# A change to a kernel

A Trainium2 kernel in raw Bass for eight cores. Each change is traced through the code before it is run; then its result is given, and at the end why.

## The inputs

From the reference program:

~~~python
kernel_name = 'mk_recurrent_d1_jaxref_1024_2796e7'
def setup_inputs(seed: int = 0):
    np.random.seed(seed)
    _w = jnp.asarray
    def _L0_attn_setup():
        import jax, jax.numpy as jnp
        import numpy as np
        PALACE_N = 64
        PALACE_BLOCK = 8
        def _palace_base():
            pid = jnp.arange(PALACE_N) // PALACE_BLOCK
            intra = pid[:, None] == pid[None, :]
            return jnp.where(intra, 1.0, 0.5).astype(jnp.float32)
        def _get_mask(T, inter_palace_weight):
            base = _palace_base()
            ii = jnp.arange(T) % PALACE_N
            base_T = base[ii[:, None], ii[None, :]]
            intra = (base_T == 1.0).astype(jnp.float32)
            inter = (base_T < 1.0).astype(jnp.float32)
            return intra + jax.nn.sigmoid(inter_palace_weight) * inter
        key = jax.random.key(seed)
        ks = jax.random.split(key, 5)
        B, T, D = (4, 2048, 1024)
        x = jax.random.normal(ks[0], (B, T, D), dtype=jnp.float32)
        s = 1.0 / np.sqrt(D)
        Wq = jax.random.normal(ks[1], (D, D), dtype=jnp.float32) * s
        Wk = jax.random.normal(ks[2], (D, D), dtype=jnp.float32) * s
        Wv = jax.random.normal(ks[3], (D, D), dtype=jnp.float32) * s
        inter_palace_weight = jnp.float32(0.1)
        return {'x': x, 'Wq': Wq, 'Wk': Wk, 'Wv': Wv, 'inter_palace_weight': inter_palace_weight}
    _L0_attn_in = _L0_attn_setup()
    def _L0_ffn_setup():
        import jax, jax.numpy as jnp
        import numpy as np
        EPS = 1e-05
        def _quantize(W):
            gamma = jnp.mean(jnp.abs(W))
            return jnp.clip(jnp.round(W / (gamma + EPS)), -1.0, 1.0)
        key = jax.random.key(seed)
        k_x, k_w1, k_b1, k_w2, k_b2 = jax.random.split(key, 5)
        n_embd = 1024
        d_ff = 4 * n_embd
        B, S = (4, 4096)
        bound1 = 1.0 / np.sqrt(n_embd)
        bound2 = 1.0 / np.sqrt(d_ff)
        x = jax.random.normal(k_x, (B, S, n_embd), dtype=jnp.float32)
        W1 = jax.random.uniform(k_w1, (d_ff, n_embd), jnp.float32, -bound1, bound1)
        b1 = jax.random.uniform(k_b1, (d_ff,), jnp.float32, -bound1, bound1)
        W2 = jax.random.uniform(k_w2, (n_embd, d_ff), jnp.float32, -bound2, bound2)
        b2 = jax.random.uniform(k_b2, (n_embd,), jnp.float32, -bound2, bound2)
        return {'x': x, 'W1': W1, 'b1': b1, 'W2': W2, 'b2': b2}
    _L0_ffn_in = _L0_ffn_setup()
    _d = {
        "L0_attn_x": _L0_attn_in["x"],
        "L0_attn_Wq": _L0_attn_in["Wq"],
        "L0_attn_Wk": _L0_attn_in["Wk"],
        "L0_attn_Wv": _L0_attn_in["Wv"],
        "L0_attn_inter_palace_weight": _L0_attn_in["inter_palace_weight"],
        "L0_ffn_W1": _L0_ffn_in["W1"],
        "L0_ffn_b1": _L0_ffn_in["b1"],
        "L0_ffn_W2": _L0_ffn_in["W2"],
        "L0_ffn_b2": _L0_ffn_in["b2"],
    }
    _x0 = _d["L0_attn_x"]
    _d["L0_attn_x"] = jax.random.normal(jax.random.fold_in(jax.random.key(seed), 1), (8, 2048, 1024), dtype=_x0.dtype)
    del _x0
    return _d
~~~

## The kernel

This version passes the check below. Parts that the changes do not touch are left out, as marked.

~~~python
import contextlib
import numpy as np
import concourse.bass as bass
import concourse.mybir as mybir
from concourse.bass_utils import run_bass_kernel_spmd
F32 = mybir.dt.float32
BF16 = mybir.dt.bfloat16
AF = mybir.ActivationFunctionType
ALU = mybir.AluOpType
AX = mybir.AxisListType
T, D, F = 2048, 1024, 4096
H, HD = 16, 64
HP = H // 2
DC = D // 128
KC = T // 128
TS = T // 512
NQ = 4
FCQ = F // NQ // 128
NITP = HP * TS
NGR = NITP * KC // 2
# ... lines 21 to 39 stand in the diff
        slot[8 * i - 3] = ("Q", i)
# ... lines 41 to 49 stand in the diff
    for g in free:
        if vs:
            slot[g] = vs.pop(0)
# ... lines 53 to 92 stand in the diff
def build_nc():
    nc = bass.Bass("TRN2", target_bir_lowering=False)
    xP = nc.dram_tensor("xP", [T, D], F32, kind="ExternalInput").ap()
    xT = nc.dram_tensor("xT", [D, T], F32, kind="ExternalInput").ap()
# ... lines 97 to 101 left out
    b1d = nc.dram_tensor("b1r", [128, F // 128], F32, kind="ExternalInput").ap()
    b2d = nc.dram_tensor("b2r", [128, DC], F32, kind="ExternalInput").ap()
    ipwd = nc.dram_tensor("ipw", [128, 1], F32, kind="ExternalInput").ap()
    idd = nc.dram_tensor("ident", [128, 128], BF16, kind="ExternalInput").ap()
    outT = nc.dram_tensor("outT", [D, T], F32, kind="ExternalOutput").ap()
# ... lines 107 to 115 stand in the diff
    o_att = o
    qb = [at(o + 2048 * i, 1024, BF16) for i in range(2)]
# ... lines 118 to 125 stand in the diff
    un = [at(o + 1024 * i, 512, BF16) for i in range(2)]
# ... lines 127 to 133 stand in the diff
    assert o_att + 2048 * (ER + 4) <= o
    o_y = o
    y = at(o, DC * T, BF16)
    o += 2 * DC * T
# ... lines 138 to 140 left out
    gam = [at(o_y + 8192 * i, 2048, F32) for i in range(GR)]
    wv = [at(o_h + 20480, DC * 512, BF16), at(o_y + 8192 * GR, DC * 512, BF16)]
    xs = [at(o_h + 4096 * i, 1024, F32) for i in range(XR)]
    xh = [at(o_h + 16384 + 2048 * i, 1024, BF16) for i in range(2)]
    stg = [at(o + 4096 * i, 1024, F32) for i in range(SR)]
# ... lines 146 to 161 stand in the diff
    o += 192
    onesf = at(o, 128, F32)
    o += 512
    ipwt, sge, sgp, sig, epsT = [at(o + 32 * i, 1, F32) for i in range(5)]
    o += 160
    bst = [at(o + 64 * i, 12, F32) for i in range(2)]
    o += 128
    bmv = [at(o + 32 * i, 2, F32) for i in range(2)]
# ... lines 170 to 188 stand in the diff
    d_id, d_b1, d_b2, d_ipw = sem("d_id"), sem("d_b1"), sem("d_b2"), sem("d_ipw")
    d_x = [sem(f"d_x{i}") for i in range(XR)]
    d_wv = [sem(f"d_wv{i}") for i in range(2)]
# ... lines 192 to 207 stand in the diff
        if on_v:
            e.wait_ge(v_u, max(on_v))
        if on_a:
            e.wait_ge(a_u, max(on_a))
    def sync_program(e):
        for tc in range(KC):
# ... lines 214 to 216 left out
            if tc == 0:
                e.dma_start(out=ident[:], in_=idd[:]).then_inc(d_id, 16)
            if tc == XR - 1:
                e.dma_start(out=ipwt[:], in_=ipwd[:]).then_inc(d_ipw, 16)
                e.dma_start(out=b1r[:], in_=b1d[:]).then_inc(d_b1, 16)
                e.dma_start(out=b2r[:], in_=b2d[:]).then_inc(d_b2, 16)
        for kind, i in STAGE:
            if kind == "gam":
                src = (w1d if i < NGAM else w2d)[256 * (i % NGAM):256 * (i % NGAM + 1), :]
                if i >= GR:
                    e.wait_ge(v_gam, i - GR + 1)
                e.dma_start(out=gam[i % GR][:], in_=src.rearrange("(b p) n -> p b n", p=128)
                            ).then_inc(d_gam[i % GR], 16)
            else:
                qi, j = i // 16, i % 16
                row = (qi * 8 + j % 8) * 128
                if i >= SR:
                    e.wait_ge(v_qz, i - SR + 1)
# ... lines 235 to 241 stand in the diff
        e.dma_start(out=wq[:], in_=wqd[0:128, :]).then_inc(d_wq, 16)
        e.wait_ge(v_xh, KC - 4)
        e.dma_start(out=wv[1][:], in_=wvd[128:256, :]).then_inc(d_wv[1], 16)
        for hp in range(1, HP):
            e.wait_ge(p_u, U_OF[("K", hp - 1, TS - 1)] + 1)
# ... lines 247 to 319 stand in the diff
                e.wait_ge(a_xn, tc - 1)
            for c in range(DC):
                mm = e.transpose(PSh[:, 1024 * (tc % 2) + 128 * c:1024 * (tc % 2) + 128 * (c + 1)],
                                 xh[tc % 2][:, c * 128:(c + 1) * 128], ident[:])
            mm.then_inc(p_tr, 1)
        def v_first(tc):
            e.wait_ge(a_xn, tc + 1)
            if tc >= 2:
                e.wait_ge(a_v, tc - 1)
            for c in range(DC):
                mm = e.matmul(bank(2 + tc % 2), xn[:, c * T + tc * 128:c * T + (tc + 1) * 128],
                              wv[0][:, c * 512:(c + 1) * 512], start=(c == 0), stop=(c == DC - 1))
            mm.then_inc(p_v, 1)
        e.wait_ge(d_id, 16)
        for tc in range(KC):
            transposes(tc)
            if tc == 1:
                e.wait_ge(d_wv[0], 16)
            if tc >= 1:
                v_first(tc - 1)
            if tc >= 4 and tc % 4 == 0:
                unit(("K", 0, tc // 4 - 1))
                if tc == 4:
# ... lines 343 to 405 stand in the diff
            e.wait_ge(p_tr, tc + 1)
            e.activation(out=xn.rearrange("p (c t) -> p c t", c=DC)[:, :, tc * 128:(tc + 1) * 128],
                         in_=PSh[:, 1024 * (tc % 2):1024 * (tc % 2 + 1)].rearrange("p (c t) -> p c t", c=DC),
# ... lines 409 to 417 stand in the diff
                         bias=epsT[:, 0:1]).then_inc(a_lnv, 1)
            e.wait_ge(a_lnv, tc + 1)
            if tc >= 2:
                e.wait_ge(v_xh, tc - 1)
            e.activation(out=rsd[tc % 2][:], in_=lnv[tc % 2][:], func=AF.Exp, scale=-0.5).then_inc(a_rs, 1)
# ... lines 423 to 426 left out
            if tc == XR:
                e.wait_ge(d_ipw, 16)
                e.activation(out=sge[:], in_=ipwt[:], func=AF.Exp, scale=-1.0).then_inc(a_sg, 1)
# ... lines 430 to 457 stand in the diff
        def send(n):
            dc, ts = LASTF2[n][2], LASTF2[n][3]
# ... lines 460 to 472 stand in the diff
                if n >= 2:
# ... lines 474 to 480 stand in the diff
            send(n)
        for i in range(ER):
# ... lines 483 to 489 stand in the diff
            for i in range(2):
                e.bn_stats(out=bst[tc % 2][:, 6 * i:6 * i + 6],
                           in_=xs[tc % XR][:, 512 * i:512 * i + 512]).then_inc(v_st, 1)
# ... lines 493 to 496 left out
        def normalise(tc):
            e.wait_ge(a_rs, tc + 1)
            e.wait_ge(v_mv, tc + 1)
            if tc >= 2:
                e.wait_ge(p_tr, tc - 1)
            e.tensor_scalar(out=xh[tc % 2][:], in0=xs[tc % XR][:], scalar1=bmv[tc % 2][:, 0:1],
# ... lines 503 to 526 stand in the diff
                                op0=ALU.mult, op1=ALU.add).then_inc(v_u, 1)
                e.wait_ge(v_u, EV_AT[u])
                e.tensor_single_scalar(out=thrn[k][:], in_=thr[k][:], scalar=-1.0, op=ALU.mult).then_inc(v_thr, 1)
            elif u[0] == "F1":
                qi, fc, ts = u[1], u[2], u[3]
                if F_OF[u] == 0:
                    e.wait_ge(d_b1, 16)
                e.tensor_scalar(out=h[:, fc * T + ts * 512:fc * T + (ts + 1) * 512], in0=src,
                                scalar1=b1r[:, qi * FCQ + fc:qi * FCQ + fc + 1], scalar2=0.0,
                                op0=ALU.add, op1=ALU.max).then_inc(v_u, 1)
            else:
                qi, dc, ts = u[1], u[2], u[3]
                yt = y[:, dc * T + ts * 512:dc * T + (ts + 1) * 512]
                if qi == 0:
                    if (dc, ts) == (0, 0):
                        e.wait_ge(d_b2, 16)
                    e.tensor_single_scalar(out=yt, in_=src, scalar=b2r[:, dc:dc + 1], op=ALU.add).then_inc(v_u, 1)
                else:
# ... lines 545 to 579 stand in the diff
            dc, ts = LASTF2[n][2], LASTF2[n][3]
            e.wait_ge(a_u, EV_AT[LASTF2[n]])
            if n == 0:
                e.wait_ge(v_s, NITP)
            if n >= 3:
                e.wait_ge(v_o, n - 2)
# ... lines 586 to 596 stand in the diff
                stats(tc + 1)
            normalise(tc)
            if tc == XR + 1:
                e.wait_ge(a_sg, 1)
                e.tensor_single_scalar(out=sgp[:], in_=sge[:], scalar=1.0, op=ALU.add).then_inc(v_sg, 1)
                e.wait_ge(v_sg, 1)
                e.reciprocal(out=sig[:], in_=sgp[:]).then_inc(v_sg, 1)
            if tc >= 6 and tc % 4 == 2:
                out_of_psum(("K", 0, tc // 4 - 1))
# ... lines 606 to 628 stand in the diff
                n = LASTF2.index(u)
# ... lines 630 to 637 stand in the diff
        block.scalar(scalar_program)
        block.vector(vector_program)
# ... lines 640 to 646 left out
def _prep_inputs(x, Wq, Wk, Wv, ipw, W1, b1, W2, b2):
# ... lines 648 to 655 left out
    b1r = np.ascontiguousarray(np.asarray(b1, dtype=np.float32).reshape(F // 128, 128).T)
    b2r = np.ascontiguousarray(np.asarray(b2, dtype=np.float32).reshape(D // 128, 128).T)
    ipw_ = np.full((128, 1), np.asarray(ipw, dtype=np.float32).reshape(()), dtype=np.float32)
    ident = np.eye(128, dtype=ml_dtypes.bfloat16)
# ... lines 660 to 678 left out
~~~

## The check

Each version is built for the chip and then run in the instruction-level simulator with its race detector on. The run must end, and the outputs must be finite and agree with the reference within bounds. A version can fail by a data race, a semaphore race, a deadlock, NaN or inf, wrong values, a read of memory that it has not written, or a refusal by the build. The simulator fills memory that was never written with NaN and refuses most reads of bytes that still belong to an earlier tile.

## Change 1, to the kernel above

~~~diff
--- before.py
+++ after.py
@@ -21,19 +21,21 @@
 NGAM = F * D // (128 * 2048)
 ARENA = 206816
 XR = 4
-PR = 4
+PR = 3
+AR = 6
 QR = 4
 SR = 3
 GR = 3
 ER = 8
+RR = 24
 PRE = [("K", 0, 0), ("Q", 0), ("K", 0, 1), ("K", 0, 2), ("K", 0, 3)]
 FFN = []
 for _q in range(NQ):
     FFN += [("F1", _q, fc, ts) for fc in range(FCQ) for ts in range(TS)]
     FFN += [("F2", _q, dc, ts) for dc in range(DC) for ts in range(TS)]
 F_OF = {u: i for i, u in enumerate(FFN)}
-THR_SLOT = (30, 58)
-FFN_FROM = 32
+THR_AT = (20, 56)
+FFN_FROM = 25
 def build_slots():
     slot = [None] * NGR
     for i in range(1, NITP):
@@ -41,9 +43,6 @@
     for hp in range(1, HP):
         for ts, back in enumerate((16, 13, 10, 7)):
             slot[32 * hp - back] = ("K", hp, ts)
-    for k in range(2):
-        assert slot[THR_SLOT[k]] is None
-        slot[THR_SLOT[k]] = ("THR", k)
     free = [g for g in range(NGR) if slot[g] is None]
     vs = [("V", tc) for tc in range(KC)]
     fs = list(FFN)
@@ -53,40 +52,75 @@
         elif g >= FFN_FROM:
             slot[g] = fs.pop(0)
     return slot, fs
+def den_at(g):
+    return g // 8 - 1 if g >= 10 and g % 8 == 2 else None
 SLOT, TAIL = build_slots()
-UNITS = PRE + [u for u in SLOT if u is not None] + TAIL
+RING = list(PRE)
+for _g in range(NGR):
+    if den_at(_g) is not None:
+        RING.append(("D", den_at(_g)))
+    if _g in THR_AT:
+        RING.append(("THR", THR_AT.index(_g)))
+    if SLOT[_g] is not None:
+        RING.append(SLOT[_g])
+UNITS = [u for u in RING if u[0] != "D"] + TAIL
 NPRE = len(PRE)
-NATT = len(UNITS) - len(TAIL)
 U_OF = {u: i for i, u in enumerate(UNITS)}
 LASTF2 = [("F2", NQ - 1, dc, ts) for dc in range(DC) for ts in range(TS)]
-BANK = [6 + i % 2 if i < NATT else (i - NATT) % 8 for i in range(len(UNITS))]
+RBANKS = (5, 6, 7)
+TBANKS = (0, 1, 2, 3, 5, 6, 7, 4)
+BANK = {u: RBANKS[n % 3] for n, u in enumerate(RING)}
+BANK.update({u: TBANKS[n % 8] for n, u in enumerate(TAIL)})
+PREV = {u: RING[n - 3] for n, u in enumerate(RING) if n >= 3}
+for _n, _u in enumerate(TAIL):
+    if _n >= 8:
+        PREV[_u] = TAIL[_n - 8]
+    elif BANK[_u] in RBANKS:
+        PREV[_u] = [u for u in RING if BANK[u] == BANK[_u]][-1]
+UPPER = {u: n for n, u in enumerate([u for u in RING[NPRE:] if u[0] != "THR"])}
 ON_ACT = {u for u in TAIL if u[0] == "F1"} | set(LASTF2)
+for _g in range(NGR):
+    if SLOT[_g] is not None and SLOT[_g][0] == "V":
+        ON_ACT.add(SLOT[_g])
+    if SLOT[_g] is not None and SLOT[_g][0] == "F1" and _g % 8 != 1 and (_g < THR_AT[1] or SLOT[_g][3] % 2 == 1):
+        ON_ACT.add(SLOT[_g])
 EV_AT = {}
 _n = [0, 0]
 for _u in UNITS:
     _n[_u in ON_ACT] += 1
     EV_AT[_u] = _n[_u in ON_ACT]
 GAM_AT = {}
-for _i in range(NGAM):
-    GAM_AT.setdefault(4 + (3 * _i) // 2, []).append(_i)
-for _i in range(NGAM):
-    GAM_AT.setdefault(29 + (7 * _i) // 4, []).append(NGAM + _i)
-THR_EV = {THR_SLOT[0] + 1: 0, THR_SLOT[1] + 1: 1}
+for _i in range(2 * NGAM):
+    GAM_AT.setdefault((5 * _i) // 8, []).append(_i)
+for _i in range(2 * NGAM):
+    GAM_AT.setdefault(21 + (9 * _i) // 8, []).append(2 * NGAM + _i)
 NQZ = len(FFN) // 4
-def quant_after(f):
-    return f // 4 + 2 if f % 4 == 1 and f // 4 + 2 < NQZ else None
+def below_at(g):
+    if g in (THR_AT[0] + 2, THR_AT[0] + 4):
+        return (g - THR_AT[0]) // 2 - 1
+    return below_after(SLOT[g - 2]) if g >= 2 else None
+def below_after(u):
+    if u in F_OF and F_OF[u] % 4 == 1 and F_OF[u] // 4 + 2 < NQZ:
+        return F_OF[u] // 4 + 2
+    return None
+def above_at(g):
+    if g in (THR_AT[0] + 2, THR_AT[0] + 4):
+        return (g - THR_AT[0]) // 2 - 1
+    return above_after(SLOT[g - 2]) if g >= 2 else None
+def above_after(u):
+    if u in F_OF and F_OF[u] % 4 == 3 and F_OF[u] // 4 + 2 < NQZ:
+        return F_OF[u] // 4 + 2
+    return None
 STAGE = []
-for _g in range(NGR + 1):
-    STAGE += [("gam", i) for i in GAM_AT.get(_g, [])]
-    if THR_EV.get(_g) == 0:
-        STAGE += [("qz", 0), ("qz", 1)]
-    if _g >= 1 and SLOT[_g - 1] in F_OF:
-        if quant_after(F_OF[SLOT[_g - 1]]) is not None:
-            STAGE.append(("qz", quant_after(F_OF[SLOT[_g - 1]])))
+for _g in range(NGR + 2):
+    STAGE += [("gam", i // 2) for i in GAM_AT.get(_g, []) if i % 2 == 0]
+    if below_at(_g) is not None:
+        STAGE.append(("qz", below_at(_g)))
 for _u in TAIL:
-    if quant_after(F_OF[_u]) is not None:
-        STAGE.append(("qz", quant_after(F_OF[_u])))
+    if below_after(_u) is not None:
+        STAGE.append(("qz", below_after(_u)))
 assert len(STAGE) == 2 * NGAM + NQZ
+assert [g for g in range(NGR + 2) if below_at(g) == 8][0] > THR_AT[1] + 2
 def perm_for(t):
     pid = (np.arange(t) % 64) // 8
     return np.argsort(pid, kind="stable")
@@ -107,9 +141,9 @@
     arena = nc.alloc_sbuf_tensor("arena", [128, ARENA], mybir.dt.uint8).ap()
     def at(off, cols, dtype):
         return arena[0:128, off:off + cols * (2 if dtype == BF16 else 4)].bitcast(dtype)
-    vt = at(2 * T, HP * KC * 192, BF16)
-    s_of = [at(0 if p == 0 else 2 * T + 2 * KC * 192 * (p - 1), T, BF16) for p in range(HP)]
-    o = 2 * T + 2 * HP * KC * 192
+    vt = at(2 * T, HP * KC * 128, BF16)
+    s_of = [at(2 * T * p, T, BF16) for p in range(HP)]
+    o = 2 * T + 2 * HP * KC * 128
     o_xn = o
     xn = at(o, DC * T, BF16)
     o += 2 * DC * T
@@ -118,8 +152,12 @@
     o += 4096
     kb = [at(o + 2 * T * i, T, BF16) for i in range(2)]
     o += 4 * T
-    pt = [at(o + 2048 * i, 1024, BF16) for i in range(PR)]
-    o += 2048 * PR
+    pt = [at(o + 4096 * i, 2048, BF16) for i in range(PR)]
+    o += 4096 * PR
+    aq = [at(o + 2048 * i, 1024, BF16) for i in range(AR)]
+    o += 2048 * AR
+    odd = at(o, 1024, BF16)
+    o += 2048
     wq = at(o, 1024, BF16)
     wk = at(o + 2048, 1024, BF16)
     o += 4096
@@ -127,7 +165,9 @@
     lnd = at(o + 2048, 512, F32)
     rcp = at(o + 4096, 512, BF16)
     o += 5120
-    xr = [at(o_xn + 2048 * i, 512, F32) for i in range(ER)]
+    o_xr = o_att + 2048 * (ER + 4)
+    xr = [at(o_xr + 2048 * i if i < 8 else o_xn + 2048 * (i - 8), 512, F32) for i in range(RR)]
+    assert o_xr + 2048 * 8 <= o
     ot = [at(o_att + 2048 * i, 512, F32) for i in range(ER)]
     cb = [at(o_att + 2048 * (ER + i), 512, F32) for i in range(3)]
     gb = [at(o_att + 2048 * (ER + 3) + 1024 * i, 512, BF16) for i in range(2)]
@@ -146,16 +186,14 @@
     o += 4096 * SR
     wz = [at(o + 2048 * i, 1024, BF16) for i in range(QR)]
     o += 2048 * QR
-    lt = at(o, 1024, BF16)
-    o += 2048
     ident = at(o, 128, BF16)
     o += 256
     b1r = at(o, F // 128, F32)
     o += 128
     b2r = at(o, DC, F32)
     o += 32
-    gred = at(o, 2 * NGAM, F32)
-    o += 128
+    gred = at(o, 4 * NGAM, F32)
+    o += 256
     gsum = [at(o + 32 * i, 1, F32) for i in range(2)]
     thr = [at(o + 64 + 32 * i, 1, F32) for i in range(2)]
     thrn = [at(o + 128 + 32 * i, 1, F32) for i in range(2)]
@@ -170,19 +208,15 @@
     lnv = [at(o + 64 + 32 * i, 1, F32) for i in range(2)]
     rsd = [at(o + 128 + 32 * i, 1, F32) for i in range(2)]
     o += 192
-    biasm4 = at(o, 1, F32)
-    o += 32
+    ones = at(o, 64, BF16)
+    o += 128
     assert o <= ARENA, o
     PS = nc.alloc_psum_tensor("PS", [128, 4096], F32).ap()
     PSh = PS.bitcast(BF16)
     def bank(i):
         return PS[:, 512 * i:512 * (i + 1)]
-    def v_a(hp, kc):
-        return vt[:, 192 * (hp * KC + kc):192 * (hp * KC + kc) + 128]
-    def v_b(hp, kc):
-        return vt[:, 192 * (hp * KC + kc) + 64:192 * (hp * KC + kc) + 192]
     def v_heads(half, kc):
-        return vt.rearrange("p (h k a c) -> p h k a c", h=HP, k=KC, a=3)[:, 4 * half:4 * half + 4, kc, 0:3:2, :]
+        return vt.rearrange("p (h k c) -> p h k c", h=HP, k=KC)[:, 4 * half:4 * half + 4, kc, :]
     es = contextlib.ExitStack()
     def sem(name):
         return es.enter_context(nc.semaphore(name))
@@ -192,16 +226,18 @@
     d_wq, d_wk = sem("d_wq"), sem("d_wk")
     d_gam = [sem(f"d_gam{i}") for i in range(GR)]
     d_stg = [sem(f"d_stg{i}") for i in range(SR)]
-    d_xr = [sem(f"d_xr{i}") for i in range(ER)]
+    d_xr = [sem(f"d_xr{i}") for i in range(RR)]
     d_out = [sem(f"d_out{i}") for i in range(ER)]
-    p_tr, p_v, p_u, p_s, p_pv = sem("p_tr"), sem("p_v"), sem("p_u"), sem("p_s"), sem("p_pv")
+    p_tr, p_v, p_u, p_pv, p_d = sem("p_tr"), sem("p_v"), sem("p_u"), sem("p_pv"), sem("p_d")
+    p_s = [sem("p_sa"), sem("p_sb")]
+    p_hu, p_hpv = sem("p_hu"), sem("p_hpv")
     a_sg, a_lnv, a_rs, a_xn, a_v = sem("a_sg"), sem("a_lnv"), sem("a_rs"), sem("a_xn"), sem("a_v")
     a_exp, a_ln, a_rc, a_u = sem("a_exp"), sem("a_ln"), sem("a_rc"), sem("a_u")
     v_c, v_sg, v_st, v_mv, v_xh = sem("v_c"), sem("v_sg"), sem("v_st"), sem("v_mv"), sem("v_xh")
-    v_u, v_n, v_s = sem("v_u"), sem("v_n"), sem("v_s")
+    v_u, v_n, v_s, v_t = sem("v_u"), sem("v_n"), sem("v_s"), sem("v_t")
+    v_f = sem("v_f")
     v_gam, v_gs, v_thr, v_lt, v_qz = sem("v_gam"), sem("v_gs"), sem("v_thr"), sem("v_lt"), sem("v_qz")
     v_cb, v_o = sem("v_cb"), sem("v_o")
-    g_one = sem("g_one")
     def wait_out_of_psum(e, units):
         on_v = [EV_AT[u] for u in units if u not in ON_ACT]
         on_a = [EV_AT[u] for u in units if u in ON_ACT]
@@ -235,7 +271,6 @@
                 e.dma_start(out=stg[i % SR][:], in_=(w1d if j < 8 else w2d)[row:row + 128, :]
                             ).then_inc(d_stg[i % SR], 16)
     def gpsimd_program(e):
-        e.memset(vt.rearrange("p (h a c) -> p h a c", a=3, c=64)[:, :, 1, :], 1.0).then_inc(g_one, 1)
         e.wait_ge(d_x[0], 16)
         e.dma_start(out=wv[0][:], in_=wvd[0:128, :]).then_inc(d_wv[0], 16)
         e.dma_start(out=wk[:], in_=wkd[0:128, :]).then_inc(d_wk, 16)
@@ -247,73 +282,89 @@
             e.dma_start(out=wk[:], in_=wkd[hp * 128:(hp + 1) * 128, :]).then_inc(d_wk, 16)
             e.wait_ge(p_u, U_OF[("Q", hp * TS - 1)] + 1)
             e.dma_start(out=wq[:], in_=wqd[hp * 128:(hp + 1) * 128, :]).then_inc(d_wq, 16)
-        e.wait_ge(p_u, U_OF[("F1", NQ - 1, FCQ - 1, TS - 1)] + 1)
+        e.wait_ge(v_s, NITP)
         for i, u in enumerate(LASTF2):
             dc, ts = u[2], u[3]
-            if i >= ER:
-                e.wait_ge(v_o, i - ER + 1)
-            e.dma_start(out=xr[i % ER][:], in_=xT[dc * 128:(dc + 1) * 128, ts * 512:(ts + 1) * 512]
-                        ).then_inc(d_xr[i % ER], 16)
+            if i == ER:
+                e.wait_ge(p_u, U_OF[("F1", NQ - 1, FCQ - 1, TS - 1)] + 1)
+            if i >= RR:
+                e.wait_ge(v_o, i - RR + 1)
+            e.dma_start(out=xr[i % RR][:], in_=xT[dc * 128:(dc + 1) * 128, ts * 512:(ts + 1) * 512]
+                        ).then_inc(d_xr[i % RR], 16)
     def tensor_program(e):
+        def eight(out, stationary, moving, first=True):
+            for c in range(8):
+                mm = e.matmul(out, stationary[:, c * 128:(c + 1) * 128], moving[c],
+                              start=(first and c == 0), stop=(c == 7))
+            mm.then_inc(p_u, 1)
+        def eight_half(r, u, stationary, moving):
+            rows = slice(64 * r, 64 * r + 64)
+            for c in range(8):
+                for m in range(2):
+                    mm = e.matmul(bank(BANK[u])[64 * m:64 * m + 64, :], stationary[c][rows, 64 * m:64 * m + 64],
+                                  moving[c][rows, :], start=(r == 0 and c == 0), stop=(r == 1 and c == 7),
+                                  tile_position=(64 * r, 64 * m))
+                if c == 7:
+                    mm.then_inc(p_u if r == 1 else p_hu, 1)
+                yield c == 7
+        def wait_for_bank(u):
+            if u in PREV:
+                if PREV[u][0] == "D":
+                    e.wait_ge(a_ln, PREV[u][1] + 1)
+                else:
+                    wait_out_of_psum(e, [PREV[u]])
+        def wait_for_operands(u):
+            if u[0] == "K":
+                if u[2] == 0:
+                    e.wait_ge(d_wk, 16 * (u[1] + 1))
+            elif u[0] == "Q":
+                if u[1] % TS == 0:
+                    e.wait_ge(d_wq, 16 * (u[1] // TS + 1))
+            elif u[0] == "V":
+                if u[1] == 0:
+                    e.wait_ge(d_wv[1], 16)
+            else:
+                if u[3] == 0:
+                    e.wait_ge(v_qz, F_OF[u] // 4 + 1)
+                if u[0] == "F2" and u[2] == 0:
+                    wait_out_of_psum(e, [("F1", u[1], fc, u[3]) for fc in range(FCQ)])
+        def slices(src, ts):
+            return [src[:, c * T + ts * 512:c * T + (ts + 1) * 512] for c in range(8)]
+        def stationary_of(u):
+            return wk if u[0] == "K" else wq if u[0] == "Q" else wz[F_OF[u] // 4 % QR]
+        def moving_of(u):
+            if u[0] == "K":
+                return slices(xn, u[2])
+            if u[0] == "Q":
+                return slices(xn, u[1] % TS)
+            return slices(xn if u[0] == "F1" else h, u[3])
         def unit(u):
-            i = U_OF[u]
-            out = bank(BANK[i])
-            before = [j for j in range(i) if BANK[j] == BANK[i]]
-            if before:
-                wait_out_of_psum(e, [UNITS[before[-1]]])
-            if u[0] == "K":
-                hp, ts = u[1], u[2]
-                if ts == 0:
-                    e.wait_ge(d_wk, 16 * (hp + 1))
-                for c in range(DC):
-                    mm = e.matmul(out, wk[:, c * 128:(c + 1) * 128],
-                                  xn[:, c * T + ts * 512:c * T + (ts + 1) * 512],
-                                  start=(c == 0), stop=(c == DC - 1))
-            elif u[0] == "Q":
-                hp, ts = u[1] // TS, u[1] % TS
-                if ts == 0:
-                    e.wait_ge(d_wq, 16 * (hp + 1))
-                for c in range(DC):
-                    mm = e.matmul(out, wq[:, c * 128:(c + 1) * 128],
-                                  xn[:, c * T + ts * 512:c * T + (ts + 1) * 512],
-                                  start=(c == 0), stop=(c == DC - 1))
-            elif u[0] == "V":
-                tc = u[1]
-                if tc == 0:
-                    e.wait_ge(d_wv[1], 16)
-                for c in range(DC):
-                    mm = e.matmul(out, xn[:, c * T + tc * 128:c * T + (tc + 1) * 128],
-                                  wv[1][:, c * 512:(c + 1) * 512],
-                                  start=(c == 0), stop=(c == DC - 1))
-            elif u[0] == "THR":
-                e.wait_ge(v_gs, u[1] + 1)
-                mm = e.matmul(out[:, 0:1], onesf[:], gsum[u[1]][:], start=True, stop=True)
-            elif u[0] == "F1":
-                n = F_OF[u] // 4
-                ts = u[3]
-                if ts == 0:
-                    e.wait_ge(v_qz, n + 1)
-                for c in range(DC):
-                    mm = e.matmul(out, wz[n % QR][:, c * 128:(c + 1) * 128],
-                                  xn[:, c * T + ts * 512:c * T + (ts + 1) * 512],
-                                  start=(c == 0), stop=(c == DC - 1))
-            else:
-                n = F_OF[u] // 4
-                qi, dc, ts = u[1], u[2], u[3]
-                last = qi == NQ - 1
-                if ts == 0:
-                    e.wait_ge(v_qz, n + 1)
-                if dc == 0:
-                    wait_out_of_psum(e, [("F1", qi, fc, ts) for fc in range(FCQ)])
-                if last:
-                    wait_out_of_psum(e, [("F2", qi - 1, dc, ts)])
-                    e.matmul(out, ident[:], y[:, dc * T + ts * 512:dc * T + (ts + 1) * 512],
-                             start=True, stop=False)
-                for c in range(FCQ):
-                    mm = e.matmul(out, wz[n % QR][:, c * 128:(c + 1) * 128],
-                                  h[:, c * T + ts * 512:c * T + (ts + 1) * 512],
-                                  start=(c == 0 and not last), stop=(c == FCQ - 1))
-            mm.then_inc(p_u, 1)
+            out = bank(BANK[u])
+            wait_for_bank(u)
+            wait_for_operands(u)
+            last = u[0] == "F2" and u[1] == NQ - 1
+            if last:
+                dc, ts = u[2], u[3]
+                wait_out_of_psum(e, [("F2", NQ - 2, dc, ts)])
+                e.matmul(out, ident[:], y[:, dc * T + ts * 512:dc * T + (ts + 1) * 512], start=True, stop=False)
+            eight(out, stationary_of(u), moving_of(u), first=not last)
+        def unit_half(r, u):
+            if r == 0:
+                wait_for_bank(u)
+                wait_for_operands(u)
+            else:
+                e.wait_ge(p_hu, UPPER[u] + 1)
+            if u[0] == "V":
+                yield from eight_half(r, u, [xn[:, c * T + u[1] * 128:c * T + (u[1] + 1) * 128] for c in range(8)],
+                                      [wv[1][:, c * 512:(c + 1) * 512] for c in range(8)])
+            else:
+                w = stationary_of(u)
+                yield from eight_half(r, u, [w[:, c * 128:(c + 1) * 128] for c in range(8)], moving_of(u))
+        def threshold(u):
+            wait_for_bank(u)
+            e.wait_ge(v_gs, u[1] + 1)
+            e.matmul(bank(BANK[u])[:, 0:1], onesf[:], gsum[u[1]][:], start=True, stop=True).then_inc(p_u, 1)
+            yield True
         def transposes(tc):
             e.wait_ge(v_xh, tc + 1)
             if tc >= 2:
@@ -343,63 +394,146 @@
                     unit(("Q", 0))
         v_first(KC - 1)
         unit(("K", 0, TS - 1))
-        def scores(g):
+        def scores(r, g):
             itp, j = g // 8, g % 8
             hp, qs = itp // TS, itp % TS
-            if g == 0:
-                e.wait_ge(a_xn, KC)
-                e.wait_ge(a_v, KC)
-            if j == 0:
-                wait_out_of_psum(e, [("Q", itp)])
-            if j % 2 == 0 and qs == 0:
-                wait_out_of_psum(e, [("K", hp, j // 2)])
-            q0, q1 = 256, 768
-            step = None
-            if j // 2 == qs:
-                q0, step = (0, 512) if j % 2 == 0 else (256, 512)
-            for kc in (2 * j, 2 * j + 1):
-                gi = itp * KC + kc
-                b = 2 * (kc % 2)
-                if gi >= 2:
-                    e.wait_ge(a_exp, gi - 1)
-                for hh in range(2):
-                    rows = slice(64 * hh, 64 * hh + 64)
-                    if step is None:
-                        rhs = qb[itp % 2][rows, q0:q1]
-                    else:
-                        rhs = qb[itp % 2].rearrange("p (b s c) -> p b s c", b=2, s=2)[rows, :, q0 // 256, :]
-                    mm = e.matmul(bank(b + hh), kb[hp % 2][rows, kc * 128:(kc + 1) * 128], rhs,
-                                  start=True, stop=True, tile_position=(64 * hh, 0))
-                mm.then_inc(p_s, 1)
-        def pv(g):
+            rows = slice(64 * r, 64 * r + 64)
+            if r == 0:
+                if g == 0:
+                    e.wait_ge(a_xn, KC)
+                    e.wait_ge(a_v, KC)
+                if j == 0:
+                    wait_out_of_psum(e, [("Q", itp)])
+                if j % 2 == 0 and qs == 0:
+                    wait_out_of_psum(e, [("K", hp, j // 2)])
+            if g >= 1:
+                e.wait_ge(a_exp, 2 * g - 1 + r)
+            if j // 2 != qs:
+                rhs = qb[itp % 2][rows, 256:768]
+            elif j % 2 == 0:
+                rhs = qb[itp % 2].rearrange("p (b s c) -> p b s c", b=2, s=2)[rows, :, 0, :]
+            else:
+                rhs = qb[itp % 2].rearrange("p (b s c) -> p b s c", b=2, s=2)[rows, :, 1, :]
+            for k in range(2):
+                for m in range(2):
+                    col = (2 * j + k) * 128 + 64 * m
+                    mm = e.matmul(bank(2 * r + k)[64 * m:64 * m + 64, :], kb[hp % 2][rows, col:col + 64], rhs,
+                                  start=True, stop=True, tile_position=(64 * r, 64 * m))
+                if k == 1:
+                    mm.then_inc(p_s[r], 1)
+                yield False
+        def pv(r, g):
             itp, j = g // 8, g % 8
             hp = itp // TS
-            if j == 0 and itp >= 1:
-                e.wait_ge(v_n, 2 * itp)
-                e.wait_ge(a_ln, 2 * itp)
-            if g == HP // 2 * TS * 8:
-                wait_out_of_psum(e, [("V", tc) for tc in range(KC)])
-            for kc in (2 * j, 2 * j + 1):
-                gi = itp * KC + kc
-                e.wait_ge(a_exp, gi + 1)
-                e.matmul(bank(4), v_a(hp, kc), pt[gi % PR][:, 0:512], start=(kc == 0), stop=(kc == KC - 1))
-                e.matmul(bank(5), v_b(hp, kc), pt[gi % PR][:, 512:1024], start=(kc == 0),
-                         stop=(kc == KC - 1)).then_inc(p_pv, 1)
+            rows = slice(64 * r, 64 * r + 64)
+            if r == 0:
+                if j == 0 and itp >= 1:
+                    e.wait_ge(v_n, itp)
+                if g == HP // 2 * TS * 8:
+                    wait_out_of_psum(e, [("V", tc) for tc in range(KC)])
+                if g >= 1:
+                    e.wait_ge(p_pv, 2 * g)
+                e.wait_ge(a_exp, 2 * g + 2)
+            else:
+                e.wait_ge(p_hpv, g + 1)
+            for k in range(2):
+                kc = 2 * j + k
+                for hh in range(2):
+                    col = 128 * (hp * KC + kc) + 64 * hh
+                    mm = e.matmul(bank(4)[64 * hh:64 * hh + 64, :], vt[rows, col:col + 64],
+                                  pt[g % PR][rows, 1024 * k + 512 * hh:1024 * k + 512 * hh + 512],
+                                  start=(r == 0 and kc == 0), stop=(r == 1 and kc == KC - 1),
+                                  tile_position=(64 * r, 64 * hh))
+                if r == 1:
+                    mm.then_inc(p_pv, 1)
+                elif k == 1:
+                    mm.then_inc(p_hpv, 1)
+                yield False
+        def den(r, itp):
+            u = ("D", itp)
+            rows = slice(64 * r, 64 * r + 64)
+            if r == 0:
+                wait_for_bank(u)
+                e.wait_ge(v_f, 4 * itp + 4)
+            else:
+                e.wait_ge(p_hu, UPPER[u] + 1)
+            for k in range(4):
+                for hh in range(2):
+                    mm = e.matmul(bank(BANK[u])[64 * hh:64 * hh + 64, :], ones[rows, :],
+                                  aq[(4 * itp + k) % AR][rows, 512 * hh:512 * hh + 512],
+                                  start=(r == 0 and k == 0), stop=(r == 1 and k == 3), tile_position=(64 * r, 64 * hh))
+                if k == 3:
+                    mm.then_inc(p_d if r == 1 else p_hu, 1)
+                yield k == 3
+        def last_den(k):
+            n = 4 * (NITP - 1) + k
+            if k == 0:
+                e.wait_ge(v_n, NITP)
+                e.wait_ge(v_f, n + 4)
+            for q in range(4):
+                mm = e.matmul(bank(4)[32 * q:32 * q + 32, :], ones[:, 0:32],
+                              aq[n % AR][:, 512 * (q // 2):512 * (q // 2) + 512],
+                              start=(k == 0), stop=(k == 3), tile_position=(0, 32 * q))
+            if k == 3:
+                mm.then_inc(p_d, 1)
+        def upper(w):
+            if den_at(w) is not None:
+                yield from den(0, den_at(w))
+            if w >= 2:
+                yield from pv(0, w - 2)
+            if w < NGR:
+                yield from scores(0, w)
+                if SLOT[w] is not None:
+                    yield from unit_half(0, SLOT[w])
+        def lower_attention(w):
+            if w < NGR:
+                yield from scores(1, w)
+            else:
+                yield False
+                yield False
+            if w >= 2:
+                yield from pv(1, w - 2)
+        def lower_ring():
+            for u in RING[NPRE:]:
+                if u[0] == "D":
+                    yield from den(1, u[1])
+                elif u[0] == "THR":
+                    yield from threshold(u)
+                else:
+                    yield from unit_half(1, u)
         e.wait_ge(v_c, 3)
-        e.wait_ge(g_one, 1)
-        for g in range(NGR):
-            scores(g)
-            if g >= 1:
-                pv(g - 1)
-            if SLOT[g] is not None:
-                unit(SLOT[g])
-        pv(NGR - 1)
+        ring = lower_ring()
+        ended = []
+        taken = 0
+        inside = False
+        now = 0
+        for w in range(NGR + 2):
+            first = 4 if den_at(w) is not None else 0
+            if w in THR_AT:
+                ended.append(now)
+            up, low, p = upper(w), lower_attention(w), 0
+            while True:
+                end = next(up, None)
+                if end is None and p >= first + 6:
+                    break
+                if end:
+                    ended.append(now)
+                if first + 2 <= p < first + 6:
+                    next(low, None)
+                elif inside or (taken < len(ended) and now > ended[taken] + 2):
+                    inside = not next(ring)
+                    taken += not inside
+                p, now = p + 1, now + 1
+        for end in ring:
+            pass
         for n, u in enumerate(TAIL):
             if n == 0:
-                e.wait_ge(a_exp, NITP * KC)
-            if n == 4:
-                e.wait_ge(v_n, 2 * NITP)
-                e.wait_ge(a_ln, 2 * NITP)
+                e.wait_ge(a_exp, 2 * NGR)
+            if n == 3:
+                for k in range(4):
+                    last_den(k)
+            if n == 7:
+                e.wait_ge(a_ln, NITP)
             unit(u)
     def scalar_program(e):
         def to_xn(tc):
@@ -409,9 +543,9 @@
                          func=AF.Copy).then_inc(a_xn, 1)
         def to_vt(tc):
             e.wait_ge(p_v, tc + 1)
-            e.activation(out=v_heads(0, tc), in_=bank(2 + tc % 2).rearrange("p (h a c) -> p h a c", h=4, a=2),
+            e.activation(out=v_heads(0, tc), in_=bank(2 + tc % 2).rearrange("p (h c) -> p h c", h=4),
                          func=AF.Copy).then_inc(a_v, 1)
-        e.wait_ge(v_c, 2)
+        e.wait_ge(v_c, 1)
         for tc in range(KC):
             e.wait_ge(v_mv, tc + 1)
             e.activation(out=lnv[tc % 2][:], in_=bmv[tc % 2][:, 1:2], func=AF.Ln,
@@ -430,28 +564,44 @@
         to_xn(KC - 1)
         to_vt(KC - 2)
         to_vt(KC - 1)
-        def exps(gi):
-            b = 1024 * (gi % 2)
-            e.wait_ge(p_s, gi + 1)
-            if gi >= PR:
-                e.wait_ge(p_pv, gi - PR + 1)
-            e.activation(out=pt[gi % PR][:], in_=PS[:, b:b + 1024], func=AF.Exp,
-                         scale=0.125, bias=biasm4[:, 0:1]).then_inc(a_exp, 1)
+        def exps(r, g):
+            e.wait_ge(p_s[r], g + 1)
+            if r == 0 and g >= PR:
+                e.wait_ge(p_pv, 2 * (g - PR) + 2)
+                e.wait_ge(v_t, g - PR + 1)
+            e.activation(out=pt[g % PR].rearrange("p (k h c) -> p k h c", k=2, h=2)[:, :, r, :],
+                         in_=PS[:, 1024 * r:1024 * r + 1024].rearrange("p (k c) -> p k c", k=2), func=AF.Exp,
+                         scale=0.125, bias=-4.0).then_inc(a_exp, 1)
         def ln_den(itp):
-            e.wait_ge(p_pv, (itp + 1) * KC)
-            e.activation(out=lnd[0:64, :], in_=bank(4)[64:128, :], func=AF.Ln).then_inc(a_ln, 1)
-            e.activation(out=lnd[64:128, :], in_=bank(5)[0:64, :], func=AF.Ln).then_inc(a_ln, 1)
+            e.wait_ge(p_d, itp + 1)
+            e.activation(out=lnd[:], in_=bank(4 if itp == NITP - 1 else BANK[("D", itp)]),
+                         func=AF.Ln).then_inc(a_ln, 1)
         def recip(itp):
-            e.wait_ge(a_ln, 2 * itp + 2)
+            e.wait_ge(a_ln, itp + 1)
             if itp >= 1:
                 e.wait_ge(v_s, itp)
             e.activation(out=rcp[:], in_=lnd[:], func=AF.Exp, scale=-1.0).then_inc(a_rc, 1)
-        for g in range(NGR):
-            exps(2 * g)
-            if g >= 8 and g % 8 == 0:
+        def out_of_psum(u):
+            e.wait_ge(p_u, U_OF[u] + 1)
+            src = bank(BANK[u])
+            if u[0] == "V":
+                e.activation(out=v_heads(1, u[1]), in_=src.rearrange("p (h c) -> p h c", h=4),
+                             func=AF.Copy).then_inc(a_u, 1)
+            else:
+                qi, fc, ts = u[1], u[2], u[3]
+                if EV_AT[u] == KC + 1:
+                    e.wait_ge(d_b1, 16)
+                e.activation(out=h[:, fc * T + ts * 512:fc * T + (ts + 1) * 512], in_=src, func=AF.Relu,
+                             bias=b1r[:, qi * FCQ + fc:qi * FCQ + fc + 1]).then_inc(a_u, 1)
+        for g in range(NGR + 2):
+            if g >= 2 and SLOT[g - 2] in ON_ACT:
+                out_of_psum(SLOT[g - 2])
+            if g >= 11 and g % 8 == 3:
                 ln_den(g // 8 - 1)
-            exps(2 * g + 1)
-            if g >= 8 and g % 8 == 1:
+            if g < NGR:
+                exps(0, g)
+                exps(1, g)
+            if g >= 11 and g % 8 == 3:
                 recip(g // 8 - 1)
         ln_den(NITP - 1)
         recip(NITP - 1)
@@ -460,13 +610,9 @@
             e.wait_ge(v_o, n + 1)
             e.dma_start(out=outT[dc * 128:(dc + 1) * 128, ts * 512:(ts + 1) * 512],
                         in_=ot[n % ER][:]).then_inc(d_out[n % ER], 16)
-        e.wait_ge(d_b1, 16)
         for u in TAIL:
             if u[0] == "F1":
-                qi, fc, ts = u[1], u[2], u[3]
-                e.wait_ge(p_u, U_OF[u] + 1)
-                e.activation(out=h[:, fc * T + ts * 512:fc * T + (ts + 1) * 512], in_=bank(BANK[U_OF[u]]),
-                             func=AF.Relu, bias=b1r[:, qi * FCQ + fc:qi * FCQ + fc + 1]).then_inc(a_u, 1)
+                out_of_psum(u)
             elif u in ON_ACT:
                 n = LASTF2.index(u)
                 e.wait_ge(p_u, U_OF[u] + 1)
@@ -474,7 +620,7 @@
                     e.wait_ge(v_cb, n - 1)
                 else:
                     e.wait_ge(v_s, NITP)
-                e.activation(out=gb[n % 2][:], in_=bank(BANK[U_OF[u]]), func=AF.Silu).then_inc(a_u, 1)
+                e.activation(out=gb[n % 2][:], in_=bank(BANK[u]), func=AF.Silu).then_inc(a_u, 1)
                 if n >= 3:
                     send(n - 3)
         for n in range(len(LASTF2) - 3, len(LASTF2)):
@@ -483,7 +629,7 @@
             e.wait_ge(d_out[i], 16 * (len(LASTF2) // ER))
     def vector_program(e):
         e.memset(epsT[:], 1e-5).then_inc(v_c, 1)
-        e.memset(biasm4[:], -4.0).then_inc(v_c, 1)
+        e.memset(ones[:], 1.0).then_inc(v_c, 1)
         e.memset(onesf[:], 1.0).then_inc(v_c, 1)
         def stats(tc):
             e.wait_ge(d_x[tc % XR], 16 * (tc // XR + 1))
@@ -503,24 +649,22 @@
                             scalar2=rsd[tc % 2][:, 0:1], op0=ALU.subtract, op1=ALU.mult).then_inc(v_xh, 1)
         def out_of_psum(u):
             i = U_OF[u]
-            src = bank(BANK[i])
+            src = bank(BANK[u])
             e.wait_ge(p_u, i + 1)
             if u[0] == "K":
                 hp, ts = u[1], u[2]
                 if hp >= 2:
-                    e.wait_ge(p_s, (hp - 1) * TS * KC)
+                    e.wait_ge(p_s[1], (hp - 1) * TS * 8)
                 e.tensor_copy(out=kb[hp % 2][:, ts * 512:(ts + 1) * 512], in_=src).then_inc(v_u, 1)
             elif u[0] == "Q":
                 itp = u[1]
                 if itp == 0:
                     e.wait_ge(v_sg, 2)
                 if itp >= 2:
-                    e.wait_ge(p_s, (itp - 1) * KC)
+                    e.wait_ge(p_s[1], (itp - 1) * 8)
                 e.tensor_single_scalar(out=qb[itp % 2][:, 256:768], in_=src, scalar=sig[:, 0:1], op=ALU.mult)
                 e.tensor_copy(out=qb[itp % 2].rearrange("p (a c) -> p a c", a=4)[:, 0:4:3, :],
                               in_=src.rearrange("p (a c) -> p a c", a=2)).then_inc(v_u, 1)
-            elif u[0] == "V":
-                e.tensor_copy(out=v_heads(1, u[1]), in_=src.rearrange("p (h a c) -> p h a c", h=4, a=2)).then_inc(v_u, 1)
             elif u[0] == "THR":
                 k = u[1]
                 e.tensor_scalar(out=thr[k][:], in0=src[:, 0:1], scalar1=0.5 / (D * F), scalar2=0.5e-5,
@@ -545,35 +689,47 @@
                     e.wait_ge(v_u, EV_AT[("F2", qi - 1, dc, ts)])
                     e.tensor_tensor(out=yt, in0=yt, in1=src, op=ALU.add).then_inc(v_u, 1)
         def absolute_sum(i):
-            e.wait_ge(d_gam[i % GR], 16 * (i // GR + 1))
-            e.tensor_reduce(out=gred[:, i:i + 1], in_=gam[i % GR][:], axis=AX.X, op=ALU.add,
-                            apply_absolute_value=True).then_inc(v_gam, 1)
-            if i % NGAM == NGAM - 1:
-                k = i // NGAM
+            n = i // 2
+            e.wait_ge(d_gam[n % GR], 16 * (n // GR + 1))
+            e.tensor_reduce(out=gred[:, i:i + 1], in_=gam[n % GR][:, 1024 * (i % 2):1024 * (i % 2) + 1024],
+                            axis=AX.X, op=ALU.add, apply_absolute_value=True).then_inc(v_gam, 1)
+            if i % (2 * NGAM) == 2 * NGAM - 1:
+                k = i // (2 * NGAM)
                 e.wait_ge(v_gam, i + 1)
-                e.tensor_reduce(out=gsum[k][:], in_=gred[:, k * NGAM:(k + 1) * NGAM], axis=AX.X,
+                e.tensor_reduce(out=gsum[k][:], in_=gred[:, 2 * k * NGAM:2 * (k + 1) * NGAM], axis=AX.X,
                                 op=ALU.add).then_inc(v_gs, 1)
-        def quantise(n):
+        def below(n):
             k = n // 8 % 2
             e.wait_ge(v_thr, k + 1)
             e.wait_ge(d_stg[n % SR], 16 * (n // SR + 1))
-            if n >= 1:
-                e.wait_ge(v_qz, n)
-            e.tensor_single_scalar(out=lt[:], in_=stg[n % SR][:], scalar=thrn[k][:, 0:1],
-                                   op=ALU.is_lt).then_inc(v_lt, 1)
-            e.wait_ge(v_lt, n + 1)
             if n >= QR:
                 e.wait_ge(p_u, U_OF[FFN[4 * (n - QR) + 3]] + 1)
-            e.scalar_tensor_tensor(out=wz[n % QR][:], in0=stg[n % SR][:], scalar=thr[k][:, 0:1], in1=lt[:],
+            e.tensor_single_scalar(out=wz[n % QR][:], in_=stg[n % SR][:], scalar=thrn[k][:, 0:1],
+                                   op=ALU.is_lt).then_inc(v_lt, 1)
+        def above(n):
+            k = n // 8 % 2
+            e.wait_ge(v_lt, n + 1)
+            e.scalar_tensor_tensor(out=wz[n % QR][:], in0=stg[n % SR][:], scalar=thr[k][:, 0:1], in1=wz[n % QR][:],
                                    op0=ALU.is_gt, op1=ALU.subtract).then_inc(v_qz, 1)
         def numerators(itp):
             e.wait_ge(p_pv, (itp + 1) * KC)
-            e.tensor_copy(out=un[itp % 2][0:64, :], in_=bank(4)[0:64, :]).then_inc(v_n, 1)
-            e.tensor_copy(out=un[itp % 2][64:128, :], in_=bank(5)[64:128, :]).then_inc(v_n, 1)
+            e.tensor_copy(out=un[itp % 2][:], in_=bank(4)).then_inc(v_n, 1)
+        def tile_sum(g):
+            n = g // 2
+            e.wait_ge(a_exp, 2 * g + 2)
+            if g % 2 == 0 and n >= AR:
+                e.wait_ge(p_d, (n - AR) // 4 + 1)
+            if g % 2 == 1 and g >= 3:
+                e.wait_ge(v_f, n)
+            e.tensor_tensor(out=(odd if g % 2 else aq[n % AR])[:], in0=pt[g % PR][:, 0:1024],
+                            in1=pt[g % PR][:, 1024:2048], op=ALU.add).then_inc(v_t, 1)
+        def four_sum(n):
+            e.wait_ge(v_t, 2 * n + 2)
+            e.tensor_tensor(out=aq[n % AR][:], in0=aq[n % AR][:], in1=odd[:], op=ALU.add).then_inc(v_f, 1)
         def attended(itp):
             hp, qs = itp // TS, itp % TS
             e.wait_ge(a_rc, itp + 1)
-            e.wait_ge(v_n, 2 * itp + 2)
+            e.wait_ge(v_n, itp + 1)
             e.tensor_tensor(out=s_of[hp][:, qs * 512:(qs + 1) * 512], in0=un[itp % 2][:],
                             in1=rcp[:], op=ALU.mult).then_inc(v_s, 1)
         def product(n):
@@ -586,11 +742,11 @@
             e.tensor_tensor(out=cb[n % 3][:], in0=gb[n % 2][:], in1=s_of[dc][:, ts * 512:(ts + 1) * 512],
                             op=ALU.mult).then_inc(v_cb, 1)
         def result(n):
-            e.wait_ge(d_xr[n % ER], 16 * (n // ER + 1))
+            e.wait_ge(d_xr[n % RR], 16 * (n // RR + 1))
             if n >= ER:
                 e.wait_ge(d_out[n % ER], 16 * (n // ER))
             e.wait_ge(v_cb, n + 1)
-            e.tensor_tensor(out=ot[n % ER][:], in0=cb[n % 3][:], in1=xr[n % ER][:], op=ALU.add).then_inc(v_o, 1)
+            e.tensor_tensor(out=ot[n % ER][:], in0=cb[n % 3][:], in1=xr[n % RR][:], op=ALU.add).then_inc(v_o, 1)
         stats(0)
         for tc in range(KC):
             if tc + 1 < KC:
@@ -606,23 +762,28 @@
                 if tc == 6:
                     out_of_psum(("Q", 0))
         out_of_psum(("K", 0, TS - 1))
-        for g in range(NGR + 1):
-            done = SLOT[g - 1] if g >= 1 else None
-            if done is not None:
-                out_of_psum(done)
-            if g >= 8 and g % 8 == 0:
+        for g in range(NGR + 2):
+            if g - 2 in THR_AT:
+                out_of_psum(("THR", THR_AT.index(g - 2)))
+            if g >= 2 and SLOT[g - 2] is not None and SLOT[g - 2] not in ON_ACT:
+                out_of_psum(SLOT[g - 2])
+            if 1 <= g <= NGR:
+                tile_sum(g - 1)
+            if 2 <= g <= NGR and g % 2 == 0:
+                four_sum(g // 2 - 1)
+            if g >= 9 and g % 8 == 1:
                 numerators(g // 8 - 1)
-            if g >= 8 and g % 8 == 2:
+            if g >= 13 and g % 8 == 5:
                 attended(g // 8 - 1)
+            if below_at(g) is not None:
+                below(below_at(g))
+            if above_at(g) is not None:
+                above(above_at(g))
             for i in GAM_AT.get(g, []):
                 absolute_sum(i)
-            if THR_EV.get(g) == 0:
-                quantise(0)
-                quantise(1)
-            if done in F_OF and quant_after(F_OF[done]) is not None:
-                quantise(quant_after(F_OF[done]))
-        attended(NITP - 1)
-        for u in TAIL:
+        for n, u in enumerate(TAIL):
+            if n == 7:
+                attended(NITP - 1)
             if u not in ON_ACT:
                 out_of_psum(u)
             elif u[0] == "F2":
@@ -630,8 +791,10 @@
                 product(n)
                 if n >= 1:
                     result(n - 1)
-            if quant_after(F_OF[u]) is not None:
-                quantise(quant_after(F_OF[u]))
+            if below_after(u) is not None:
+                below(below_after(u))
+            if above_after(u) is not None:
+                above(above_after(u))
         result(len(LASTF2) - 1)
     with nc.Block() as block:
         block.tensor(tensor_program)
~~~

### Trace

1. Hunks, in order.
- Constants: PR=3 (wider tiles), AR=6, RR=24, THR_AT, FFN_FROM=25. THR leaves SLOT. RING adds the D entries. BANK and PREV become dictionaries, over banks 5, 6, 7 for the RING units. ON_ACT gains V and many F1.
- GAM_AT now holds `range(2 * NGAM)` twice, so one entry is half a gam tile. Quantise splits into below and above. STAGE appends `("gam", i // 2)` for even i.
- Arena: vt shrinks to 128 columns, s_of moves, pt, aq and odd are sized, xr has 24 places, lt is dropped, gred doubles, and ones replaces biasm4.
- Semaphores: p_s pair, p_hu, p_hpv, p_d, v_t, v_f; g_one goes.
- GpSimd: the memset goes and the xr prefetch starts at v_s.
- Tensor: 64-row halves for scores, pv, den and units, with an interleaving loop.
- Scalar: exps per head, `bias=-4.0`, out_of_psum on ACT.
- Vector: absolute_sum by halves, tile_sum, four_sum, in-place wz, new order.

2. Sizes: NITP=32, NGR=256, NGAM=16. Arena bytes, from the printed terms: vt ends at 36864, xn 69632, qb and kb 81920, pt 94208, aq 106496, odd 108544, wq and wk 112640, un, lnd and rcp 117760, y 150528, h 183296 (its own line is left out; 32768 assumed from FCQ*T), stg 195584, wz 203776. The small tiles bring it to about 205824, below 206816. The xr low part ends at 94208+16384=110592, below 117760.

3. Does s_of overwrite live V? s_of[p] starts at 4096p, which is vt for pair p-1. `attended(4p)` waits for v_n, and numerators wait p_pv (itp+1)*16, after every read of pair p-1. Ordered.

4. Row tiles and PSUM. Scores use `bank(2 * r + k)`, so the halves have separate banks. In pv both halves write bank 4: upper waits `p_pv, 2 * g`, lower waits `p_hpv, g + 1`. In a ring unit, lower waits `p_hu, UPPER[u] + 1`. At w=10 the upper den takes p=0..3, pv p=4,5, scores p=6,7, unit p=8..15. Lower scores are at p=6,7 and lower pv at p=8,9, after upper pv. Two row tiles in one bank are therefore never in flight together. Each column half gets its own start, and on trn2 the bits clear per bank and quadrant.

5. Does the ring lag lead to a deadlock? Normally the lower unit of window w starts in w+1 and ends in w+2, and evacuation is in iteration w+2. The free slots 20, 23 and 24 are None, so those windows have 6 positions. S22 then ends at w=25, p=10, while Vector iteration 24 waits for it. PE needs up to there a_exp 50; `exps(0, 24)` needs v_t 22, which tile_sum(21) gives in iteration 22. S25 has PREV THR 0, evacuated in iteration 22. No cycle. At 56..58: the D at 58 has PREV THR 1, issued at w=57, p=6, evacuated first in iteration 58. S58 has PREV S56, ended at w=58, p=2, before its upper part at p=8. This closes too.

6. Tail: 178 FFN units fit the slots, so TAIL has 78. ACT stands at ln_den(31) until last_den at n=3, which waits v_n 32 and v_f 128, both from Vector iterations up to 257. Vector reaches `attended(31)` at n=7 after above(46) and above(47). No cycle.

7. b1r: FFN[0] is in slot 26, so it is on ACT, and Vector's `F_OF[u] == 0` wait is never met. ACT waits d_b1 at EV_AT 17 (iteration 28). Vector's first F1 is at slot 33, after tile_sum waits on a_exp increments issued after that wait. Ordered.

8. wz: below(n) waits `p_u` of FFN[4(n-4)+3], and above waits v_lt n+1 before reading wz in place. stg is reloaded only after v_qz i-2, an above increment, so both reads are done.

9. `bias=-4.0` replaces a [128,1] tile. The Trainium skill's ScalarE activation page allows immediate scale and bias in the instruction; whether the builder accepts this constant is not visible.

10. gam: who frees a slot? Vector:
`e.tensor_reduce(out=gred[:, i:i + 1], in_=gam[n % GR][:, 1024 * (i % 2):...` with `.then_inc(v_gam, 1)` and n=i//2. So v_gam now counts halves, up to 64. The sync program, outside every hunk, keeps
`if i >= GR: e.wait_ge(v_gam, i - GR + 1)`
where i counts whole tiles 0..31. Tile i overwrites tile i-3, whose last read raises v_gam to 2(i-3)+2 = 2i-4, but the wait asks for i-2.

11. First trips. i=3: wait v_gam ≥ 1, met by absolute_sum(0), which read columns 0..1023 of gam[0]. The DMA then writes all 2048 columns. absolute_sum(1) reads columns 1024..2047 of gam[0] and would raise v_gam to 2; nothing makes the DMA wait for it. i=4: wait 2, while tile 1 is read by sums 2 and 3 (v_gam 4). i=16: wait 14, needed 28, so tile 13 may be overwritten before either half is read. Last, i=31: wait 29, needed 58.

12. Could another wait on the sync queue order it? The STAGE entries before gam 3 are gam 0..2, without waits; qz begins at step 22 of the loop that builds STAGE. The x loads come before, in the preamble, and absolute_sum starts only after it. A qz wait on v_qz comes much later. Nothing closes i=3. In the other direction, the `d_gam[n % GR]` wait in absolute_sum orders only its own load before the read.

13. Consequence on d_gam: load 6 waits v_gam 4, which shows only tiles 0 and 1 read, so it may start before load 3 (same semaphore) has been waited for. Increments of two loads can then mix on d_gam[0]. This follows later than the overwrite of tile 0. The threshold could also be shifted by wrong sums.

14. Ranking: the unordered DMA write of gam[0] against the Vector read of its second half is met first and is in the program on every schedule; the d_gam semaphore mixing comes after it. The constant bias is an unproved risk of a build refusal. The forecast is a data race on the gam buffers.

Verdict before the run: it fails with a data race (chance of passing: 5 in 100).

### Result

The version failed with a data race.

~~~text
RaceCondition: Single-core race (core 0)
WRITE(arena) without proper synchronization with prior op READ(arena) which is DVE instruction #77, but this WRITE is only synchronized with DVE instructions through #76. The current op is SDMA packets on HWDGE queue of SP (qSPDynamicHW) engines 0,1,2,3,4,5,6,7,8,9,10,11,12,13,14,15 (#23 on engine 0).
Prior Instruction I-18344 : DVE TensorReduce out=[dt.float32@arena_set+51049:[[51704, 128], [1, 1]]] in=[dt.float32@arena_set+30464:[[51704, 128], [1, 1024]]] op=AluOpType.add axis=AxisListType.X apply_absolute_value=True  update:S[v_gam]++1
Current Instruction I-20840 :  SP DMACopy out=[dt.float32@arena_set+29440:[[51704, 128], [1024, 2], [1, 1024]]] in=[dt.float32@w1b_set+786432:[[1024, 128], [131072, 2], [1, 1024]]] queue=qSPDynamicHW mode=Copy oob_is_err=True cce_op=AluOpType.bypass single_packet=False ant_dge_precooked=True  update:S[d_gam0]+=16
~~~

## Trying a fix

Steps 10 and 11 found this fault: DVE #77 is a half-tile TensorReduce over 1024 columns, while the SP copy on d_gam0, two blocks of 1024, is ordered only through #76. The reuse wait must count both halves, 2 * (i - GR) + 2.

~~~diff
--- before.py
+++ after.py
@@ -261,5 +261,5 @@
                 src = (w1d if i < NGAM else w2d)[256 * (i % NGAM):256 * (i % NGAM + 1), :]
                 if i >= GR:
-                    e.wait_ge(v_gam, i - GR + 1)
+                    e.wait_ge(v_gam, 2 * (i - GR) + 2)
                 e.dma_start(out=gam[i % GR][:], in_=src.rearrange("(b p) n -> p b n", p=128)
                             ).then_inc(d_gam[i % GR], 16)
~~~

Tile 3 now waits for 2 and tile 31 for 58, so both halves of the old tile are read and its d_gam wait is past before a reload. The stricter wait adds no cycle: load n needs sum 2n-5, which Vector issues before sum 2n and before the quantise steps queued behind that load. No space changes. The remaining risk is a second fault in the untested attention or tail ordering. Chance of passing: 82 in 100.

The patched version passed the check.

The run confirms that waiting for both halves removes the race and that no second fault shows in the simulator; the patched version was not run on a chip. The patch cures the fault: `2 * (i - GR) + 2` is the count of the replaced tile's last read. It gives up only reloads issued before both halves of the replaced tile are summed, and keeps the whole change. No other printed wait on `v_gam` needs mending.

## Why change 1 failed

The deciding rule is code arithmetic: the awaited count must cover the last read of the slot. Before the change one reduction read one whole gam tile and raised `v_gam` once, so a wait that counted tiles was exact.

A chip is exposed too: the Trainium skill's architecture overview says engines run in parallel, ordered only by semaphores. A tile may be overwritten unread and the threshold be wrong (not run).

The trace in hindsight. Steps 10 and 11 decided it, and both hold: their counts recompute (2i-4 against i-2; 4, 28 and 58 needed against 2, 14 and 29).

Step 2's "about 205824" adds up to 205760, still below 206816; it assumed h's 32768 bytes, whose line is left out. The message confirms the gam base at 117760 bytes, where step 2 ends un, lnd and rcp.

The doubt in step 9 is settled: the build accepted `bias=-4.0`. Step 13's mixing on d_gam[0] is real by the printed waits, not run. In the patched version load 6 waits for v_gam 8, after sum 6 has waited for load 3, so it is gone. The passing run also agrees, in the simulator, with the closings of steps 3 to 8, though no run tested them alone.

To carry over. When a consumer's work on a buffer is split so that its semaphore rises more often per tile, recompute every wait on that semaphore, including those in engine programs the diff leaves untouched.
